# A change to a kernel

A Trainium2 kernel in Tile for eight cores. Each change is traced through the code before it is run; then its result is given, and at the end why.

## The inputs

From the reference program:

~~~python
kernel_name = 'mk_seq_postln_d1_jaxref_r8_9094c1'
~~~

The reference program's inputs, by name, type and shape, before any split over the cores:

~~~text
L0_attn_x: bfloat16 [2, 512, 512]
L0_attn_in_proj_w: bfloat16 [18560, 512]
L0_attn_conv_w: bfloat16 [10240, 1, 4]
L0_attn_conv_b: bfloat16 [10240]
L0_attn_dt_bias: bfloat16 [128]
L0_attn_A_log: bfloat16 [128]
L0_attn_D: bfloat16 [128]
L0_attn_norm_w: bfloat16 [8192]
L0_attn_out_proj_w: bfloat16 [512, 8192]
L0_ffn_lora_A: bfloat16 [8, 16, 512]
L0_ffn_lora_B: bfloat16 [8, 512, 16]
L0_ffn_W: bfloat16 [512, 512]
L0_ffn_bias: bfloat16 [512]
L0_ffn_lora_weights: bfloat16 [8]
~~~

## The kernel

This version passes the check below. Lines that stand in the diff are not repeated here, as marked.

~~~python
import numpy as np
import concourse.bass as bass
import concourse.tile as tile
from concourse import mybir
BF = mybir.dt.bfloat16
F32 = mybir.dt.float32
ALU = mybir.AluOpType
ACT = mybir.ActivationFunctionType
GROUPS = [list(range(8))]
SH = ("core_a", "core_b", "hbm")
# ... lines 11 to 17 stand in the diff
        "L0_attn_A_log": (SH,),
        "L0_attn_D": (SH,),
        "L0_attn_norm_w": (SH,),
        "L0_attn_out_proj_w": (None, SH),
    }
# ... lines 23 to 30 stand in the diff
    isl = t < 3
    iss = (t >= 3) & (t < 6)
    isn = t >= 6
    m = np.zeros((128, 16), np.float32)
    m[:, 0] = -np.isin(t, [1, 2, 4, 5, 7]).astype(np.float32)
    m[:, 1] = -np.isin(t, [2, 5]).astype(np.float32)
    for jj in range(4):
        m[:, 2 + jj] = isl * (j == jj)
# ... lines 39 to 45 stand in the diff
    sp = np.arange(32)
    ml = np.where(((kk[:, None] < 31) & (kk[:, None] < sp[None, :])) | (kk[:, None] == 31), -1e30, 0.0).astype(np.float32)
# ... lines 48 to 54 stand in the diff
    x = ins["L0_attn_x"]
# ... lines 56 to 63 stand in the diff
        wk = es.enter_context(tc.sbuf_pool(name="work", bufs=2))
        ps = es.enter_context(tc.psum_pool(name="ps", bufs=8))
# ... lines 66 to 107 stand in the diff
            for g in range(2):
                nc.gpsimd.dma_start(
# ... lines 110 to 165 stand in the diff
            )
            na = wk.tile([128, 4, 16], F32, name="na", bufs=1)
            nc.vector.scalar_tensor_tensor(out=na[:], in0=r[:], scalar=-1.0, in1=r[:], op0=ALU.mult, op1=ALU.min)
            nc.scalar.activation(na[:], na[:], ACT.Exp)
            nc.scalar.activation(na[:], na[:], ACT.Ln, bias=1.0)
            dt = cp.tile([128, 4, 16], F32, name=f"dt{b}")
            nc.vector.scalar_tensor_tensor(out=dt[:], in0=r[:], scalar=0.0, in1=na[:], op0=ALU.max, op1=ALU.add)
            nc.vector.tensor_scalar(out=dt[:], in0=dt[:], scalar1=100.0, scalar2=0.0, op0=ALU.min, op1=ALU.max)
            ln = wk.tile([128, 4, 16], F32, name="ln", bufs=1)
            nc.vector.tensor_scalar(out=ln[:], in0=dt[:], scalar1=1e-18, scalar2=None, op0=ALU.max)
            nc.scalar.activation(ln[:], ln[:], ACT.Ln)
            dtA = wk.tile([128, 4, 16], F32, name="dtA", bufs=1)
# ... lines 178 to 219 stand in the diff
                nc.vector.tensor_scalar(
# ... lines 221 to 229 stand in the diff
            bks = [bank() for _ in range(4)]
            for i in range(4):
                for q in range(4):
                    nc.tensor.matmul(
                        bks[q][32 * i:32 * i + 32, :].rearrange("p (h l) -> p h l", l=128),
                        mskb[32 * q:32 * q + 32, 0:32],
                        mskb[32 * q:32 * q + 32, 128 - 32 * i:256 - 32 * i].unsqueeze(1).to_broadcast([32, 4, 128]),
                        start=True, stop=False, tile_position=(32 * q, 32 * i), skip_group_check=True,
                    )
            for q in range(4):
                rr = slice(32 * q, 32 * q + 32)
                nc.tensor.matmul(bks[q][:], s["s1"][rr, 128 * z:128 * z + 128], s["mv"][rr, z].rearrange("p j l -> p (j l)"), start=False, stop=True, tile_position=(32 * q, 0), skip_group_check=True)
# ... lines 242 to 249 stand in the diff
            p_ = bank()
            for kt in range(4):
                nc.tensor.matmul(p_[:], lhs(kt), xT[:, kt, 512 * b:512 * b + 512], start=kt == 0, stop=kt == 3)
            k = slot[0] % NP
# ... lines 254 to 265 stand in the diff
            for k in range(4):
                for i in range(4):
                    for j in range(4):
                        nc.tensor.matmul(
                            os_[i][32 * j:32 * j + 32, :],
                            dgw[32 * i:32 * i + 32, 16 * g + 4 * j + k, :],
                            preR[32 * i:32 * i + 32, pres[(b, g, j)], 1 + k:513 + k],
                            start=k == 0, stop=k == 3, tile_position=(32 * i, 32 * j),
                        )
            for i in range(4):
                blk = 4 * g + i
                nc.scalar.activation(xcm[:, blk, bs:bs + 512], os_[i][:], ACT.Silu, bias=smf[:, CB + blk:CB + blk + 1])
                nc.sync.dma_start_transpose(out=xtm[:, b, :, 128 * blk:128 * blk + 128], in_=xcm[:, blk, bs:bs + 512])
        def scale_D(b):
            for blk in range(8):
                sl = xcm[:, blk, 512 * b:512 * b + 512]
                nc.vector.tensor_scalar(out=sl, in0=sl, scalar1=smf[:, DD + blk:DD + blk + 1], scalar2=None, op0=ALU.mult)
        def conv_bc(b):
            bs = 512 * b
            for q, dst in enumerate((bcm, ccm)):
                o_ = bank()
                for k in range(4):
                    nc.tensor.matmul(o_[:], dgb[:, 4 * q + k, :], preR[:, pres[(b, "bc", q)], 1 + k:513 + k], start=k == 0, stop=k == 3)
                nc.scalar.activation(dst[:, bs:bs + 512], o_[:], ACT.Silu, bias=smf[:, CBB + q:CBB + q + 1])
            nc.sync.dma_start_transpose(out=btm[:, b], in_=bcm[:, bs:bs + 512])
        def gate(b, blks):
            bs = 512 * b
            for blk in blks:
                p_ = bank()
                for kt in range(4):
# ... lines 296 to 307 stand in the diff
            e = s["E"][z]
            pS = bank()
            nc.tensor.matmul(pS[:, 0:128], bcm[:, c0:c0 + 128], ccm[:, c0:c0 + 128], start=True, stop=True)
            S = wk.tile([128, 128], BF, name="S")
            nc.scalar.copy(S[:], pS[:, 0:128])
# ... lines 313 to 337 stand in the diff
                o_ = nprev[:, 512 * hf:512 * hf + 512]
# ... lines 339 to 351 stand in the diff
                    blk = 4 * hf + pr
                    for t in range(2):
                        h = 2 * blk + t
                        nc.tensor.matmul(
                            pY[64 * t:64 * t + 64, 128 * pr:128 * pr + 128], xtm[:, b, z, 64 * h:64 * h + 64], M[:, h, :],
                            start=True, stop=z == 0, tile_position=(0, 64 * t),
                        )
                    if z > 0:
                        for t in range(2):
                            h = 2 * blk + t
                            nc.tensor.matmul(
# ... lines 363 to 395 stand in the diff
            mvr = wk.tile([P, 2], F32, name="mvr")
# ... lines 397 to 441 stand in the diff
            for o in range(4):
# ... lines 443 to 544 stand in the diff
~~~

## The check

Each version is built for the chip and then run in the instruction-level simulator with its race detector on. The run must end, and the outputs must be finite and agree with the reference within bounds. A version can fail by a data race, a semaphore race, a deadlock, NaN or inf, wrong values, a read of memory that it has not written, or a refusal by the build. The simulator fills memory that was never written with NaN and refuses most reads of bytes that still belong to an earlier tile. Tile gives a tile its slot at its first write; tiles of one tag take their slots in the order in which the code first writes them, while other ready work may be reordered; a deadlock over slots is found when the kernel is built. The race detector takes semaphore waits and drains, with what follows from them, as order. Queue order serves between TensorE's matmuls and transposes, except in the row-tile case below; on another engine it does not order a compute instruction's write after an earlier compute instruction's read, whatever the distance. It also counts as data races, when nothing orders them, two engines on one PSUM bank and 32-partition quadrant, reads included; two matmuls from different row tiles of one tiling mode into one bank and quadrant; and two Pool instructions in which different Q7 cores both read or both write the same 16 partitions, the cores being counted from each operand's start partition. A wait on an engine's compute instruction covers its earlier compute instructions. Most reads of SBUF or PSUM bytes last written under another tensor's name are refused, padding included.

## Change 1, to the kernel above

~~~diff
--- before.py
+++ after.py
@@ -11,7 +11,9 @@
 NH = 16
 CH = 1024
 NE = 8
-NP = 13
+K1 = 8
+K2 = 10
+NP = 14
 def input_shard_spec():
     return {
         "L0_attn_dt_bias": (SH,),
@@ -23,8 +25,6 @@
 def _consts():
     k = np.arange(128)
     tri = (k[:, None] <= k[None, :]).astype(np.float32)
-    strict = (k[:, None] > k[None, :]).astype(np.float32)
-    ones = np.ones((128, 128), np.float32)
     ident = np.eye(128, dtype=np.float32)
     t = (k % 32) // 4
     j = k % 4
@@ -39,7 +39,6 @@
         m[:, 6 + jj] = (~isl) * (j == jj)
     m[:, 10] = -1.0 * iss + 1.0 * isn
     m[:, 11] = 1.0 * isl
-    m[:, 12] = 1.0 * isn
     i32 = np.zeros((128, 32), np.float32)
     i32[k, k % 32] = 1.0
     kk = k % 32
@@ -48,7 +47,9 @@
     mr = np.zeros((128, 224), np.float32)
     mr[:, 0:96] = (kk == 31)[:, None]
     mr[:, 96:128] = (kk[:, None] == sp[None, :]) & (kk < 31)[:, None]
-    return np.concatenate([tri, strict, ones, ident, i32, m, ml, mr], axis=1)
+    f = np.concatenate([tri, ident, m], axis=1)
+    b = np.concatenate([ident, i32, ml, mr], axis=1).astype(mybir.dt.np(BF))
+    return f, b
 def kernel(tc, ins, outs):
     nc = tc.nc
     out = outs[0]
@@ -56,8 +57,9 @@
     w_in = ins["L0_attn_in_proj_w"]
     conv_w = ins["L0_attn_conv_w"]
     conv_b = ins["L0_attn_conv_b"]
-    cdram = nc.inline_tensor(_consts(), name="ssd_consts")
-    NCST = 128 * 4 + 32 + 16 + 256
+    cf, cb = _consts()
+    cdram = nc.inline_tensor(cf, name="ssd_consts")
+    bdram = nc.inline_tensor(cb, name="ssd_consts_b")
     from contextlib import ExitStack
     with ExitStack() as es:
         cp = es.enter_context(tc.sbuf_pool(name="persist", bufs=1))
@@ -66,42 +68,52 @@
         dr = es.enter_context(tc.tile_pool(name="dram", bufs=1, space=bass.MemoryType.DRAM))
         def bank(dt=F32, cols=512, p=128):
             return ps.tile([p, cols], dt, name="bk", tag="bk")
-        pid = nc.partition_id()
-        cst = cp.tile([128, NCST], F32, name="cst")
-        nc.scalar.dma_start(out=cst[:], in_=cdram[:, :])
-        tri = cst[:, 0:128]
-        strict = cst[:, 128:256]
-        ones = cst[:, 256:384]
-        ident = cst[:, 384:512]
-        i32f = cst[:, 512:544]
-        msk = cst[:, 544:560]
+        def k1(shape, dt, name):
+            return wk.tile(shape, dt, name=name, tag="k1", bufs=K1)
+        def k2(shape, dt, name):
+            return wk.tile(shape, dt, name=name, tag="k2", bufs=K2)
+        es.enter_context(
+            tc.manual_schedule(
+                engines={mybir.EngineType.PE, mybir.EngineType.Activation, mybir.EngineType.DVE, mybir.EngineType.Pool}
+            )
+        )
         xT = cp.tile([128, 4, 1024], BF, name="xT")
         xf = x[:, :, :].flatten_outer_dims()
+        def tload(o, i, eng=None):
+            (eng or nc.sync).dma_start_transpose(out=o, in_=i)
+        tload(xT[:, :, 0:512], xf[0:512, :])
+        pid = nc.partition_id()
         wdtT = cp.tile([128, 4, 16], BF, name="wdtT")
         whP = cp.tile([128, 4, 2, 4, 4, 32], BF, name="whP")
         wgT = cp.tile([128, 4, 1024], BF, name="wgT")
         wbT = cp.tile([128, 4, 128], BF, name="wbT")
         wcT = cp.tile([128, 4, 128], BF, name="wcT")
         wfT = cp.tile([128, 4, 512], BF, name="wfT")
-        def tload(o, i):
-            nc.sync.dma_start_transpose(out=o, in_=i)
         whT = cp.tile([128, 4, 1024], BF, name="whT", tag="wT")
-        def whload(c):
-            tload(whT[:, :, 256 * c:256 * c + 256], w_in[bass.ds(pid * 1024 + (8192 + 256 * c), 256), :])
-        def whperm(g):
-            for kt in range(4):
-                nc.vector.tensor_copy(whP[:, kt, g], whT[:, kt, 512 * g:512 * g + 512].rearrange("p (i j r) -> p j i r", i=4, j=4))
-        tload(xT[:, :, 0:512], xf[0:512, :])
+        cst = cp.tile([128, 272], F32, name="cst")
+        cstb = cp.tile([128, 416], BF, name="cstb")
+        for c in range(4):
+            tload(whT[:, :, 256 * c:256 * c + 256], w_in[bass.ds(pid * 1024 + (8192 + 256 * c), 256), :], nc.scalar)
         tload(wdtT[:], w_in[bass.ds(pid * 16 + 18432, 16), :])
-        whload(0)
-        whload(1)
+        nc.sync.dma_start(out=cst[:], in_=cdram[:, :])
+        nc.sync.dma_start(out=cstb[:], in_=bdram[:, :])
         tload(xT[:, :, 512:1024], xf[512:1024, :])
-        whload(2)
-        whload(3)
         tload(wbT[:], w_in[bass.ds(pid * 128 + 16384, 128), :])
         tload(wcT[:], w_in[bass.ds(pid * 128 + 17408, 128), :])
         for c in range(4):
             tload(wgT[:, :, 256 * c:256 * c + 256], w_in[bass.ds(pid * 1024 + (256 * c), 256), :])
+        tri = cst[:, 0:128]
+        ident = cst[:, 128:256]
+        msk = cst[:, 256:272]
+        identb = cstb[:, 0:128]
+        i32b = cstb[:, 128:160]
+        mskb = cstb[:, 160:416]
+        def whperm(g):
+            for kt in range(4):
+                nc.vector.tensor_copy(whP[:, kt, g], whT[:, kt, 512 * g:512 * g + 512].rearrange("p (i j r) -> p j i r", i=4, j=4))
+        hb = cp.tile([128, 32], BF, name="hb")
+        nc.gpsimd.dma_start(out=hb[:, 0:16], in_=ins["L0_attn_dt_bias"][:].partition_broadcast(128))
+        nc.gpsimd.dma_start(out=hb[:, 16:32], in_=ins["L0_attn_A_log"][:].partition_broadcast(128))
         sm = cp.tile([128, 66], BF, name="sm")
         CB, DD, NW, WP, CBB, WB = 0, 8, 16, 24, 56, 58
         for i in range(4):
@@ -110,56 +122,60 @@
                     out=sm[32 * i:32 * i + 32, WP + 16 * g:WP + 16 * g + 16].rearrange("r (j k) -> r j k", k=4),
                     in_=conv_w[bass.ds(pid * 1024 + (512 * g + 128 * i), 128), 0, :].rearrange("(j r) k -> r j k", r=32),
                 )
-        nc.scalar.dma_start(out=sm[:, CB:CB + 8], in_=conv_b[bass.ds(pid * 1024, 1024)].rearrange("(b p) -> p b", p=128), allow_slow_non_contiguous=True)
+        for q, base in enumerate((8192, 9216)):
+            nc.gpsimd.dma_start(out=sm[:, CBB + q:CBB + q + 1], in_=conv_b[bass.ds(pid * 128 + base, 128)].unsqueeze(1), allow_slow_non_contiguous=True)
+            nc.gpsimd.dma_start(out=sm[:, WB + 4 * q:WB + 4 * q + 4], in_=conv_w[bass.ds(pid * 128 + base, 128), 0, :])
+        nc.gpsimd.dma_start(out=sm[:, CB:CB + 8], in_=conv_b[bass.ds(pid * 1024, 1024)].rearrange("(b p) -> p b", p=128), allow_slow_non_contiguous=True)
         for h in range(2):
-            nc.scalar.dma_start(
+            nc.gpsimd.dma_start(
                 out=sm[64 * h:64 * h + 64, DD:DD + 8],
                 in_=ins["L0_attn_D"][:].rearrange("(b t) -> t b", t=2)[h, :].partition_broadcast(64),
                 allow_slow_non_contiguous=True,
             )
-        nc.scalar.dma_start(out=sm[:, NW:NW + 8], in_=ins["L0_attn_norm_w"][:].rearrange("(b p) -> p b", p=128), allow_slow_non_contiguous=True)
-        for q, base in enumerate((8192, 9216)):
-            nc.scalar.dma_start(out=sm[:, CBB + q:CBB + q + 1], in_=conv_b[bass.ds(pid * 128 + base, 128)].unsqueeze(1), allow_slow_non_contiguous=True)
-            nc.scalar.dma_start(out=sm[:, WB + 4 * q:WB + 4 * q + 4], in_=conv_w[bass.ds(pid * 128 + base, 128), 0, :])
-        smf = cp.tile([128, 66], F32, name="smf")
-        nc.vector.tensor_copy(smf[:], sm[:])
-        hb = cp.tile([128, 32], BF, name="hb")
-        nc.gpsimd.dma_start(out=hb[:, 0:16], in_=ins["L0_attn_dt_bias"][:].partition_broadcast(128))
-        nc.gpsimd.dma_start(out=hb[:, 16:32], in_=ins["L0_attn_A_log"][:].partition_broadcast(128))
+        nc.gpsimd.dma_start(out=sm[:, NW:NW + 8], in_=ins["L0_attn_norm_w"][:].rearrange("(b p) -> p b", p=128), allow_slow_non_contiguous=True)
+        preR = cp.tile([128, NP, 516], BF, name="preR")
+        nc.vector.memset(preR[:, :, 0:4], 0.0)
+        onesb = cp.tile([128, 128], BF, name="onesb")
+        nc.vector.memset(onesb[:], 1.0)
+        onesf = cp.tile([128, 128], F32, name="onesf")
+        nc.vector.memset(onesf[:], 1.0)
+        strict = cp.tile([128, 128], F32, name="strict")
         expA = cp.tile([128, 16], F32, name="expA")
         nc.scalar.preload_act_table_set("natural_log_exp_and_others")
         nc.scalar.activation(expA[:], hb[:, 16:32], ACT.Exp)
-        identb = cp.tile([128, 128], BF, name="identb")
-        nc.vector.tensor_copy(identb[:], ident)
-        i32b = cp.tile([128, 32], BF, name="i32b")
-        nc.vector.tensor_copy(i32b[:], i32f)
-        mskb = cp.tile([128, 256], BF, name="mskb")
-        nc.vector.tensor_copy(mskb[:], cst[:, 560:816])
+        smf = cp.tile([128, 66], F32, name="smf")
         dgw = cp.tile([128, 32, 32], BF, name="dgw")
-        nc.vector.tensor_tensor(
-            out=dgw[:],
-            in0=i32b[:].unsqueeze(1).to_broadcast([128, 32, 32]),
-            in1=sm[:, WP:WP + 32].unsqueeze(2).to_broadcast([128, 32, 32]),
-            op=ALU.mult,
-        )
         dgb = cp.tile([128, 8, 128], BF, name="dgb")
-        for q in range(8):
-            nc.vector.tensor_scalar(out=dgb[:, q, :], in0=identb[:], scalar1=smf[:, WB + q:WB + q + 1], scalar2=None, op0=ALU.mult)
+        def conv_consts():
+            nc.vector.tensor_copy(smf[:], sm[:])
+            nc.vector.tensor_tensor(
+                out=dgw[:],
+                in0=i32b.unsqueeze(1).to_broadcast([128, 32, 32]),
+                in1=sm[:, WP:WP + 32].unsqueeze(2).to_broadcast([128, 32, 32]),
+                op=ALU.mult,
+            )
+            for q in range(8):
+                nc.vector.tensor_scalar(out=dgb[:, q, :], in0=identb, scalar1=smf[:, WB + q:WB + q + 1], scalar2=None, op0=ALU.mult)
         xcm = cp.tile([128, 8, 1024], BF, name="xcm")
         xtm = cp.tile([128, 2, 4, 1024], BF, name="xtm")
         sg = cp.tile([128, 8, 1024], BF, name="sg")
         bcm = cp.tile([128, 1024], BF, name="bcm")
         ccm = cp.tile([128, 1024], BF, name="ccm")
         btm = cp.tile([128, 2, 4, 128], BF, name="btm")
-        dram_eA = [dr.tile([4, 16, 128], BF, name=f"eAd{b}") for b in range(2)]
+        dram_eA = [dr.tile([16, 512], BF, name=f"eAd{b}") for b in range(2)]
         st = {}
-        def dt_path(b):
+        def dt_a(b):
+            s = st[b] = dict(E={})
             pd = bank()
             for z in range(4):
                 for kt in range(4):
                     nc.tensor.matmul(
                         pd[:, 16 * z:16 * z + 16], xT[:, kt, 512 * b + 128 * z:512 * b + 128 * z + 128], wdtT[:, kt, :], start=kt == 0, stop=kt == 3
                     )
+            arep = k2([128, 16, 8, 4], F32, "arep")
+            lrep = k2([128, 16, 8, 4], F32, "lrep")
+            nc.vector.memset(arep[:, :, 6:8, :], 0.0)
+            nc.vector.memset(lrep[:, :, 0:6, :], 0.0)
             r = wk.tile([128, 4, 16], F32, name="r", bufs=1)
             nc.vector.tensor_tensor(
                 out=r[:], in0=pd[:, 0:64].rearrange("p (z h) -> p z h", h=16), in1=hb[:, 0:16].unsqueeze(1).to_broadcast([128, 4, 16]), op=ALU.add
@@ -178,42 +194,38 @@
             nc.vector.scalar_tensor_tensor(
                 out=dtA[:], in0=dt[:], scalar=-1.0, in1=expA[:].unsqueeze(1).to_broadcast([128, 4, 16]), op0=ALU.mult, op1=ALU.mult
             )
-            arep = wk.tile([128, 16, 8, 4], F32, name="arep", bufs=1)
-            lrep = wk.tile([128, 16, 8, 4], F32, name="lrep", bufs=1)
-            nc.vector.memset(arep[:, :, 6:8, :], 0.0)
-            nc.gpsimd.memset(lrep[:, :, 0:6, :], 0.0)
             nc.vector.tensor_copy(arep[:, :, 0:6, :], dtA[:].rearrange("p z (q j) -> p (z q) j", j=4).unsqueeze(2).to_broadcast([128, 16, 6, 4]))
             nc.vector.tensor_copy(lrep[:, :, 6:8, :], ln[:].rearrange("p z (q j) -> p (z q) j", j=4).unsqueeze(2).to_broadcast([128, 16, 2, 4]))
+            s.update(dt=dt, dtA=dtA, arep=arep, lrep=lrep)
+        def dt_b1(b):
+            s = st[b]
             pv = bank()
-            af = arep[:].rearrange("p a t j -> p (a t j)")
-            lf = lrep[:].rearrange("p a t j -> p (a t j)")
+            af = s["arep"][:].rearrange("p a t j -> p (a t j)")
+            lf = s["lrep"][:].rearrange("p a t j -> p (a t j)")
             for z in range(4):
                 nc.tensor.matmul(pv[:, 128 * z:128 * z + 128], af[:, 128 * z:128 * z + 128], tri, start=True, stop=False)
                 nc.tensor.matmul(pv[:, 128 * z:128 * z + 128], lf[:, 128 * z:128 * z + 128], ident, start=False, stop=True)
             pw = bank()
-            dtAf = dtA[:].rearrange("p z h -> p (z h)")
-            nc.tensor.matmul(pw[:, 0:64], strict, dtAf, start=True, stop=True)
-            nc.tensor.matmul(pw[:, 64:128], ones, dtAf, start=True, stop=True)
+            dtAf = s["dtA"][:].rearrange("p z h -> p (z h)")
+            nc.tensor.matmul(pw[:, 0:64], strict[:], dtAf, start=True, stop=True)
+            nc.tensor.matmul(pw[:, 64:128], onesf[:], dtAf, start=True, stop=True)
+            ear = k1([128, 512], BF, "ear")
+            nc.scalar.activation(ear[:], pv[:], ACT.Exp)
+            for q in range(4):
+                nc.sync.dma_start(out=dram_eA[b][4 * q:4 * q + 4, :], in_=ear[32 * q:32 * q + 4, :])
             ew = wk.tile([128, 128], F32, name="ew", bufs=1)
             nc.scalar.activation(ew[:], pw[:, 0:128], ACT.Exp)
-            w = cp.tile([128, 4, 16], BF, name=f"w{b}")
-            nc.vector.tensor_tensor(out=w[:], in0=ew[:, 0:64].rearrange("p (z h) -> p z h", h=16), in1=dt[:], op=ALU.mult)
-            dcy = cp.tile([128, 4, 16], F32, name=f"dcy{b}")
-            nc.vector.tensor_copy(dcy[:], ew[:, 64:128].rearrange("p (z h) -> p z h", h=16))
-            ear = wk.tile([128, 512], BF, name="ear", bufs=1)
-            nc.scalar.activation(ear[:], pv[:], ACT.Exp)
-            for q in range(4):
-                nc.scalar.dma_start(
-                    out=dram_eA[b][:, 4 * q:4 * q + 4, :].rearrange("z h l -> h z l"),
-                    in_=ear[32 * q:32 * q + 4, :].rearrange("h (z l) -> h z l", l=128),
-                )
-            hi = wk.tile([128, 512], BF, name="hi", bufs=1)
+            s.update(pv=pv, ew=ew)
+        def dt_b2(b):
+            s = st[b]
+            pv, ew = s["pv"], s["ew"]
+            hi = k1([128, 512], BF, "hi")
             nc.vector.tensor_copy(hi[:], pv[:])
-            r1 = wk.tile([128, 512], F32, name="r1", bufs=1)
+            r1 = k2([128, 512], F32, "r1")
             nc.vector.scalar_tensor_tensor(out=r1[:], in0=hi[:], scalar=msk[:, 0:1], in1=pv[:], op0=ALU.mult, op1=ALU.add)
-            mid = wk.tile([128, 512], BF, name="mid", bufs=1)
+            mid = k1([128, 512], BF, "mid")
             nc.vector.tensor_copy(mid[:], r1[:])
-            val = wk.tile([128, 512], BF, name="val", bufs=1)
+            val = k1([128, 512], BF, "val")
             nc.vector.scalar_tensor_tensor(out=val[:], in0=mid[:], scalar=msk[:, 1:2], in1=r1[:], op0=ALU.mult, op1=ALU.add)
             mv = wk.tile([128, 4, 4, 128], BF, name=f"mv{b}", tag="eab")
             for jj in range(4):
@@ -221,9 +233,13 @@
                     out=mv[:, :, jj, :], in0=val[:].rearrange("p (z l) -> p z l", l=128),
                     scalar1=msk[:, 2 + jj:3 + jj], scalar2=msk[:, 6 + jj:7 + jj], op0=ALU.mult, op1=ALU.add,
                 )
-            s1 = cp.tile([128, 512], BF, name=f"s1{b}")
+            s1 = k1([128, 512], BF, "s1")
             nc.vector.tensor_scalar(out=s1[:], in0=val[:], scalar1=msk[:, 10:11], scalar2=msk[:, 11:12], op0=ALU.mult, op1=ALU.add)
-            st[b] = dict(w=w, dcy=dcy, mv=mv, s1=s1, E={})
+            w = cp.tile([128, 4, 16], BF, name=f"w{b}")
+            nc.vector.tensor_tensor(out=w[:], in0=ew[:, 0:64].rearrange("p (z h) -> p z h", h=16), in1=s["dt"][:], op=ALU.mult)
+            dcy = cp.tile([128, 4, 16], F32, name=f"dcy{b}")
+            nc.vector.tensor_copy(dcy[:], ew[:, 64:128].rearrange("p (z h) -> p z h", h=16))
+            s.update(w=w, dcy=dcy, mv=mv, s1=s1)
         def decay(b, z):
             s = st[b]
             e = wk.tile([128, 16, 128], BF, name="e", bufs=NE)
@@ -242,8 +258,6 @@
             for q in range(4):
                 nc.scalar.activation(e[:, 4 * q:4 * q + 4, :], bks[q][:].rearrange("p (h l) -> p h l", l=128), ACT.Exp)
             s["E"][z] = e
-        preR = cp.tile([128, NP, 516], BF, name="preR")
-        nc.gpsimd.memset(preR[:, :, 0:4], 0.0)
         slot = [0]
         pres = {}
         def proj(key, lhs, b):
@@ -254,12 +268,10 @@
             slot[0] += 1
             nc.vector.tensor_copy(preR[:, k, 4:516], p_[:])
             pres[key] = k
-        def proj_x(b, g):
-            for j in range(4):
-                proj((b, g, j), lambda kt: whP[:, kt, g, j].rearrange("p i r -> p (i r)"), b)
-        def proj_bc(b):
-            for q, wt in enumerate((wbT, wcT)):
-                proj((b, "bc", q), lambda kt: wt[:, kt, :], b)
+        def proj_x(b, g, j):
+            proj((b, g, j), lambda kt: whP[:, kt, g, j].rearrange("p i r -> p (i r)"), b)
+        def proj_bc(b, q):
+            proj((b, "bc", q), lambda kt: (wbT, wcT)[q][:, kt, :], b)
         def conv_x(b, g):
             bs = 512 * b
             os_ = [bank() for _ in range(4)]
@@ -296,12 +308,12 @@
                     nc.tensor.matmul(p_[:], wgT[:, kt, 128 * blk:128 * blk + 128], xT[:, kt, bs:bs + 512], start=kt == 0, stop=kt == 3)
                 nc.scalar.activation(sg[:, blk, bs:bs + 512], p_[:], ACT.Silu)
         recvA = cp.tile([64, 512], BF, name="recvA")
-        recvB = cp.tile([48, 512], BF, name="recvB")
-        recvC = cp.tile([16, 512], BF, name="recvC")
+        recvB = cp.tile([32, 512], BF, name="recvB")
+        recvC = cp.tile([32, 512], BF, name="recvC")
         def rslot(b, z):
             if b == 0:
                 return recvA[16 * z:16 * z + 16, :]
-            return recvC[:] if z == 3 else recvB[16 * z:16 * z + 16, :]
+            return (recvC if z >= 2 else recvB)[16 * (z % 2):16 * (z % 2) + 16, :]
         def prep(b, z):
             s = st[b]
             c0 = 512 * b + 128 * z
@@ -313,25 +325,20 @@
             nc.vector.tensor_tensor(out=e[:], in0=e[:], in1=S[:].unsqueeze(1).to_broadcast([128, 16, 128]), op=ALU.mult)
             if z > 0:
                 eab = wk.tile([128, 16, 128], BF, name="eab", tag="eab")
-                nc.sync.dma_start(out=eab[:].rearrange("p h l -> p (h l)"), in_=dram_eA[b][z].rearrange("h l -> (h l)").partition_broadcast(128))
+                nc.sync.dma_start(out=eab[:], in_=dram_eA[b][:, 128 * z:128 * z + 128].partition_broadcast(128))
                 nc.vector.tensor_tensor(out=eab[:], in0=eab[:], in1=ccm[:, c0:c0 + 128].unsqueeze(1).to_broadcast([128, 16, 128]), op=ALU.mult)
                 s["C", z] = eab
-            if z < 3:
-                xs = wk.tile([128, 16, 64], BF, name="xs")
-                nc.gpsimd.tensor_tensor(
-                    out=xs[:], in0=xtm[:, b, z, :].rearrange("p (h c) -> p h c", c=64), in1=s["w"][:, z, :].unsqueeze(2).to_broadcast([128, 16, 64]), op=ALU.mult
-                )
-                s["xs", z] = xs
+        def mkxs(b, z):
+            s = st[b]
+            xs = k2([128, 16, 64], BF, "xs")
+            nc.gpsimd.tensor_tensor(
+                out=xs[:], in0=xtm[:, b, z, :].rearrange("p (h c) -> p h c", c=64), in1=s["w"][:, z, :].unsqueeze(2).to_broadcast([128, 16, 64]), op=ALU.mult
+            )
+            s["xs", z] = xs
         def state(b, z):
             s = st[b]
-            nprev = wk.tile([128, 1024], BF, name="prev")
+            nprev = k2([128, 1024], BF, "prev")
             xs = s["xs", z]
-            if z > 0:
-                prev = s["prev", z]
-                tmp = wk.tile([128, 16, 64], BF, name="ptmp", bufs=1)
-                nc.gpsimd.tensor_tensor(
-                    out=tmp[:], in0=prev[:].rearrange("p (h c) -> p h c", c=64), in1=s["dcy"][:, z, :].unsqueeze(2).to_broadcast([128, 16, 64]), op=ALU.mult
-                )
             for hf in range(2):
                 pst = bank()
                 nc.tensor.matmul(pst[:], btm[:, b, z, :], xs[:, 8 * hf:8 * hf + 8, :].rearrange("p h c -> p (h c)"), start=True, stop=True)
@@ -339,13 +346,19 @@
                 if z == 0:
                     nc.scalar.copy(o_, pst[:])
                 else:
-                    nc.vector.tensor_tensor(out=o_, in0=pst[:], in1=tmp[:, 8 * hf:8 * hf + 8, :].rearrange("p h c -> p (h c)"), op=ALU.add)
+                    nc.vector.tensor_tensor(out=o_, in0=pst[:], in1=s["tmp"][:, 8 * hf:8 * hf + 8, :].rearrange("p h c -> p (h c)"), op=ALU.add)
             s["prev", z + 1] = nprev
+            if z < 2:
+                tmp = k2([128, 16, 64], BF, "ptmp")
+                nc.gpsimd.tensor_tensor(
+                    out=tmp[:], in0=nprev[:].rearrange("p (h c) -> p h c", c=64), in1=s["dcy"][:, z + 1, :].unsqueeze(2).to_broadcast([128, 16, 64]), op=ALU.mult
+                )
+                s["tmp"] = tmp
         def yg(b, z):
             s = st[b]
             c0 = 512 * b + 128 * z
             M = s["E"][z]
-            g = wk.tile([128, 8, 128], BF, name="g")
+            g = k2([128, 8, 128], BF, "g")
             for hf in range(2):
                 pY = bank()
                 for pr in range(4):
@@ -363,33 +376,40 @@
                                 pY[64 * t:64 * t + 64, 128 * pr:128 * pr + 128], s["prev", z][:, 64 * h:64 * h + 64], s["C", z][:, h, :],
                                 start=False, stop=True, tile_position=(0, 64 * t),
                             )
-                y = wk.tile([128, 4, 128], BF, name="y")
+                y = k1([128, 4, 128], BF, "y")
                 nc.vector.tensor_tensor(out=y[:], in0=pY[:].rearrange("p (a l) -> p a l", l=128), in1=xcm[:, 4 * hf:4 * hf + 4, c0:c0 + 128], op=ALU.add)
                 nc.vector.tensor_tensor(out=g[:, 4 * hf:4 * hf + 4, :], in0=y[:], in1=sg[:, 4 * hf:4 * hf + 4, c0:c0 + 128], op=ALU.mult)
-            g2 = wk.tile([128, 8, 128], BF, name="g2", bufs=1)
-            nc.scalar.activation(g2[:], g[:], ACT.Square)
-            s["g", z] = (g, g2)
+            s["g", z] = g
+        def sq(b, z):
+            g2 = k2([128, 8, 128], BF, "g2")
+            nc.scalar.activation(g2[:], st[b]["g", z][:], ACT.Square)
+            st[b]["g2", z] = g2
         def outp(b, z):
-            g, g2 = st[b]["g", z]
+            g, g2 = st[b]["g", z], st[b]["g2", z]
+            po = bank()
+            for blk in range(4):
+                nc.tensor.matmul(po[:], g[:, blk, :], woT[:, blk, :], start=blk == 0, stop=False)
             pq = bank()
             for blk in range(8):
                 nc.tensor.matmul(pq[:, 0:1], g2[:, blk, :], onesb[:, 0:1], start=blk == 0, stop=blk == 7)
+            for blk in range(4, 8):
+                nc.tensor.matmul(po[:], g[:, blk, :], woT[:, blk, :], start=False, stop=blk == 7)
             rs = wk.tile([128, 1], F32, name="rs")
             nc.vector.tensor_scalar(out=rs[:], in0=pq[:, 0:1], scalar1=1.0 / 1024.0, scalar2=1e-5, op0=ALU.mult, op1=ALU.add)
-            nc.gpsimd.tensor_tensor(out=rs[:], in0=rs[:], in1=mhalf[:], op=ALU.pow)
-            po = bank()
-            for blk in range(8):
-                nc.tensor.matmul(po[:], g[:, blk, :], woT[:, blk, :], start=blk == 0, stop=blk == 7)
-            part = wk.tile([128, 512], BF, name="part", bufs=4)
+            nc.scalar.activation(rs[:], rs[:], ACT.Ln)
+            nc.scalar.activation(rs[:], rs[:], ACT.Exp, scale=-0.5)
+            part = wk.tile([128, 512], BF, name="part", bufs=6)
             nc.scalar.activation(part[:], po[:], ACT.Copy, scale=rs[:, 0:1])
             st[b]["part", z] = part
-        def reduce(b, z):
-            part = st[b]["part", z]
-            ro = rslot(b, z)
-            with tc.collective(replica_groups=GROUPS, shared_outs=[ro], shared_ins=[part[:]], sems=1) as cc:
+        def reduce(*bz):
+            ros = [rslot(*k) for k in bz]
+            parts = [st[b]["part", z] for b, z in bz]
+            with tc.collective(replica_groups=GROUPS, shared_outs=ros, shared_ins=[p[:] for p in parts], sems=1) as cc:
                 (sem,) = cc.sems
-                inc = cc.remote_dma_broadcast_einops(ro, part[:], remote_sem=sem, reduce="R (S p) n -> S p n", op=ALU.add)
-                cc.wait_inc(sem, inc, acquire=[ro], acquire_for_writing=[part[:]])
+                inc = 0
+                for ro, part in zip(ros, parts):
+                    inc += cc.remote_dma_broadcast_einops(ro, part[:], remote_sem=sem, reduce="R (S p) n -> S p n", op=ALU.add)
+                cc.wait_inc(sem, inc, acquire=ros, acquire_for_writing=[p[:] for p in parts])
         def layernorm(src, dst, P):
             bst = wk.tile([P, 6], F32, name="bst")
             nc.vector.bn_stats(bst[:], src)
@@ -397,45 +417,46 @@
             nc.vector.bn_aggr(mvr[:], bst[:])
             rstd = wk.tile([P, 1], F32, name="rstd")
             nc.vector.tensor_scalar(out=rstd[:], in0=mvr[:, 1:2], scalar1=1e-5, scalar2=None, op0=ALU.add)
-            nc.gpsimd.tensor_tensor(out=rstd[:], in0=rstd[:], in1=mhalf[0:P, :], op=ALU.pow)
+            nc.scalar.activation(rstd[:], rstd[:], ACT.Ln)
+            nc.scalar.activation(rstd[:], rstd[:], ACT.Exp, scale=-0.5)
             nc.vector.tensor_scalar(out=dst, in0=src, scalar1=mvr[:, 0:1], scalar2=rstd[:, 0:1], op0=ALU.subtract, op1=ALU.mult)
-        PARTS = [(recvA, 64, 0, 0), (recvB, 48, 1, 0), (recvC, 16, 1, 3)]
+        PARTS = [(recvA, 64, 0, 0), (recvB, 32, 1, 0), (recvC, 32, 1, 2)]
         every = [dr.tile([8, P, 512], BF, name=f"every{i}") for i, (_, P, _, _) in enumerate(PARTS)]
         xres = []
         def final(i):
             rc, P, b, z0 = PARTS[i]
-            v = wk.tile([P, 512], F32, name="v", bufs=1)
+            v = k2([P, 512], F32, "v")
             nc.vector.tensor_tensor(out=v[:], in0=rc[:], in1=xres[i][:], op=ALU.add)
-            x1 = wk.tile([P, 512], BF, name="x1", bufs=1)
+            x1 = k1([P, 512], BF, "x1")
             layernorm(v[:], x1[:], P)
             pt = bank(BF, 512)
             for kt in range(4):
                 nc.tensor.transpose(pt[:, P * kt:P * kt + P], x1[:, 128 * kt:128 * kt + 128], identb[0:P, 0:P])
-            x1T = wk.tile([128, 4 * P], BF, name="x1T", bufs=1)
+            x1T = k1([128, 4 * P], BF, "x1T")
             nc.vector.tensor_copy(x1T[:], pt[:, 0:4 * P])
             pf = bank()
             nc.tensor.matmul(pf[0:P, :], onesb[0:1, 0:P], biasr[0:1, :], start=True, stop=False)
             for kt in range(4):
                 nc.tensor.matmul(pf[0:P, :], x1T[:, P * kt:P * kt + P], wfT[:, kt, :], start=False, stop=kt == 3)
-            v2 = wk.tile([P, 512], F32, name="v", bufs=1)
+            v2 = k2([P, 512], F32, "v2")
             nc.vector.tensor_tensor(out=v2[:], in0=pf[0:P, :], in1=x1[:], op=ALU.add)
-            y = wk.tile([P, 512], BF, name="yo", bufs=1)
+            y = k1([P, 512], BF, "yo")
             layernorm(v2[:], y[:], P)
             with tc.collective(replica_groups=GROUPS, shared_outs=[every[i][:]], sems=1) as cc:
                 (sem,) = cc.sems
                 inc = cc.remote_dma_broadcast_einops(every[i][:], y[:], remote_sem=sem, repeat="R p f -> S R p f")
                 cc.wait_inc(sem, inc, acquire=[every[i][:]])
-            for z in range(P // 16):
-                nc.sync.dma_start(
-                    out=out[b, 128 * (z0 + z):128 * (z0 + z) + 128, :].rearrange("(r p) f -> r p f", p=16), in_=every[i][:, 16 * z:16 * z + 16, :]
-                )
+            nc.sync.dma_start(
+                out=out[b, 128 * z0:128 * z0 + 8 * P, :].rearrange("(z r p) f -> r z (p f)", p=16, r=8),
+                in_=every[i][:, :, :].rearrange("r (z p) f -> r z (p f)", p=16),
+            )
         def late_loads():
             for i, (_, P, b, z0) in enumerate(PARTS):
                 t_ = cp.tile([P, 512], BF, name=f"xres{i}")
                 for z in range(P // 16):
                     nc.gpsimd.dma_start(out=t_[16 * z:16 * z + 16, :], in_=xf[bass.ds(pid * 16 + (512 * b + 128 * (z0 + z)), 16), :])
                 xres.append(t_)
-        def ffn_weights():
+        def ffn_loads():
             loA = cp.tile([128, 512], BF, name="loA")
             nc.gpsimd.dma_start(out=loA[:], in_=ins["L0_ffn_lora_A"][:, :, :].flatten_outer_dims())
             loB = cp.tile([128, 4, 8, 16], BF, name="loB")
@@ -443,102 +464,143 @@
                 nc.gpsimd.dma_start(out=loB[:, o], in_=ins["L0_ffn_lora_B"][:, 128 * o:128 * o + 128, :].rearrange("n o r -> o n r"))
             lwb = cp.tile([128, 8], BF, name="lwb")
             nc.gpsimd.dma_start(out=lwb[:], in_=ins["L0_ffn_lora_weights"][:].partition_broadcast(128))
-            loBc = wk.tile([128, 4, 8, 16], BF, name="loBc", bufs=1)
+            biasr = cp.tile([1, 512], BF, name="biasr")
+            nc.gpsimd.dma_start(out=biasr[:], in_=ins["L0_ffn_bias"][:].unsqueeze(0))
+            return loA, loB, lwb, biasr
+        def ffn_weights():
+            loBc = k1([128, 4, 8, 16], BF, "loBc")
             for o in range(4):
                 nc.vector.scalar_tensor_tensor(
                     out=loBc[:, o], in0=loB[:, o], scalar=2.0, in1=lwb[:].unsqueeze(2).to_broadcast([128, 8, 16]), op0=ALU.mult, op1=ALU.mult
                 )
             plo = bank(BF, 512)
             for o in range(4):
-                nc.tensor.transpose(plo[:, 128 * o:128 * o + 128], loBc[:, o].rearrange("p n r -> p (n r)"), identb[:])
-            loBT = wk.tile([128, 512], BF, name="loBT", bufs=1)
+                nc.tensor.transpose(plo[:, 128 * o:128 * o + 128], loBc[:, o].rearrange("p n r -> p (n r)"), identb)
+            loBT = k1([128, 512], BF, "loBT")
             nc.vector.tensor_copy(loBT[:], plo[:])
             for kt in range(4):
                 pwf = bank()
                 nc.tensor.matmul(pwf[:], loA[:, 128 * kt:128 * kt + 128], loBT[:], start=True, stop=True)
                 nc.vector.tensor_tensor(out=wfT[:, kt, :], in0=pwf[:], in1=wfT[:, kt, :], op=ALU.add)
-        onesb = cp.tile([128, 128], BF, name="onesb")
-        nc.vector.memset(onesb[:], 1.0)
-        mhalf = cp.tile([128, 1], F32, name="mhalf")
-        nc.vector.memset(mhalf[:], -0.5)
-        with tc.manual_schedule(engines={mybir.EngineType.Activation}):
-            dt_path(0)
-            whperm(0)
-            proj_x(0, 0)
-            dt_path(1)
-            whperm(1)
-            woT = cp.tile([128, 8, 512], BF, name="woT", tag="wT")
-            tload(woT[:], ins["L0_attn_out_proj_w"][:, :])
-            tload(wfT[:], ins["L0_ffn_W"][:, :])
-            proj_x(0, 1)
-            for z in range(4):
-                decay(0, z)
-            proj_bc(0)
-            for z in range(NE - 4):
-                decay(1, z)
-            nc.scalar.preload_act_table_set("silu_and_others")
-            conv_x(0, 0)
-            proj_x(1, 0)
-            conv_x(0, 1)
-            proj_x(1, 1)
-            conv_bc(0)
-            proj_bc(1)
-            scale_D(0)
-            gate(0, range(8))
-            conv_x(1, 0)
-            conv_x(1, 1)
-            conv_bc(1)
-            scale_D(1)
+        def gates(b, *blks):
+            gate(b, blks)
+        whperm(0)
+        dt_a(0)
+        nc.vector.tensor_scalar(out=strict[:], in0=tri, scalar1=-1.0, scalar2=1.0, op0=ALU.mult, op1=ALU.add)
+        proj_x(0, 0, 0)
+        proj_x(0, 0, 1)
+        dt_b1(0)
+        whperm(1)
+        woT = cp.tile([128, 8, 512], BF, name="woT", tag="wT")
+        tload(woT[:], ins["L0_attn_out_proj_w"][:, :])
+        tload(wfT[:], ins["L0_ffn_W"][:, :])
+        proj_x(0, 0, 2)
+        dt_b2(0)
+        proj_x(0, 0, 3)
+        dt_a(1)
+        decay(0, 0)
+        proj_x(0, 1, 0)
+        dt_b1(1)
+        proj_x(0, 1, 1)
+        decay(0, 1)
+        proj_x(0, 1, 2)
+        dt_b2(1)
+        proj_x(0, 1, 3)
+        decay(0, 2)
+        proj_bc(0, 0)
+        conv_consts()
+        proj_bc(0, 1)
+        decay(0, 3)
         late_loads()
-        biasr = cp.tile([1, 512], BF, name="biasr")
-        nc.gpsimd.dma_start(out=biasr[:], in_=ins["L0_ffn_bias"][:].unsqueeze(0))
+        loA, loB, lwb, biasr = ffn_loads()
+        proj_x(1, 0, 0)
+        decay(1, 0)
+        proj_x(1, 0, 1)
+        decay(1, 1)
+        proj_x(1, 0, 2)
+        decay(1, 2)
+        proj_x(1, 0, 3)
+        decay(1, 3)
+        nc.scalar.preload_act_table_set("silu_and_others")
+        conv_x(0, 0)
+        proj_x(1, 1, 0)
+        proj_x(1, 1, 1)
+        conv_x(0, 1)
+        proj_x(1, 1, 2)
+        proj_x(1, 1, 3)
+        conv_bc(0)
+        proj_bc(1, 0)
+        proj_bc(1, 1)
         for blk in range(8):
             nc.vector.tensor_scalar(out=woT[:, blk, :], in0=woT[:, blk, :], scalar1=smf[:, NW + blk:NW + blk + 1], scalar2=None, op0=ALU.mult)
+        gates(0, 0, 1)
+        conv_x(1, 0)
+        gates(0, 2, 3)
+        conv_x(1, 1)
+        ffn_weights()
+        gates(0, 4, 5)
+        conv_bc(1)
+        scale_D(0)
+        gates(0, 6, 7)
+        mkxs(0, 0)
+        mkxs(0, 1)
+        prep(0, 0)
+        gates(1, 0)
+        prep(0, 1)
+        gates(1, 1)
+        yg(0, 0)
+        state(0, 0)
+        scale_D(1)
         for rc, P, _, _ in PARTS:
             nc.gpsimd.tensor_copy(rc[:, 0:8], xtm[0:P, 1, 3, :].rearrange("p (k c) -> p k c", c=128)[:, :, 0])
             nc.gpsimd.tensor_copy(rc[:, 8:9], btm[0:P, 1, 3, 0:1])
-        prep(0, 0)
-        prep(0, 1)
-        yg(0, 0)
-        state(0, 0)
-        gate(1, range(0, 3))
+        gates(1, 2)
         prep(0, 2)
+        mkxs(0, 2)
+        gates(1, 3, 4)
         yg(0, 1)
         state(0, 1)
-        outp(0, 0)
-        gate(1, range(3, 6))
+        gates(1, 5)
         prep(0, 3)
+        gates(1, 6)
         yg(0, 2)
         state(0, 2)
+        mkxs(1, 0)
+        gates(1, 7)
+        nc.scalar.preload_act_table_set("natural_log_exp_and_others")
+        sq(0, 0)
+        prep(1, 0)
+        outp(0, 0)
+        sq(0, 1)
+        yg(0, 3)
+        mkxs(1, 1)
+        prep(1, 1)
         outp(0, 1)
-        reduce(0, 0)
-        gate(1, range(6, 8))
-        prep(1, 0)
-        yg(0, 3)
-        outp(0, 2)
-        reduce(0, 1)
-        prep(1, 1)
+        sq(0, 2)
         yg(1, 0)
         state(1, 0)
-        outp(0, 3)
-        reduce(0, 2)
-        ffn_weights()
+        mkxs(1, 2)
+        outp(0, 2)
+        sq(0, 3)
         prep(1, 2)
         yg(1, 1)
         state(1, 1)
-        outp(1, 0)
-        reduce(0, 3)
+        outp(0, 3)
+        sq(1, 0)
+        reduce((0, 0), (0, 1), (0, 2), (0, 3))
         prep(1, 3)
         yg(1, 2)
         state(1, 2)
+        outp(1, 0)
+        sq(1, 1)
+        yg(1, 3)
         outp(1, 1)
-        reduce(1, 0)
-        yg(1, 3)
+        sq(1, 2)
+        final(0)
         outp(1, 2)
-        reduce(1, 1)
-        final(0)
+        sq(1, 3)
+        reduce((1, 0), (1, 1))
         outp(1, 3)
-        reduce(1, 2)
-        reduce(1, 3)
+        reduce((1, 2), (1, 3))
         final(1)
         final(2)
~~~

### Trace

1. The diff, hunk by hunk.
- Constants: K1=8, K2=10, NP 13 to 14. `_consts` drops `strict`, `ones` and mask column 12, and returns an fp32 and a bf16 array.
- Setup: tags `k1` and `k2`; `manual_schedule` over PE, Activation, DVE and Pool; `whT` transposes move to `nc.scalar`; `strict` and `onesf` are built on DVE; small loads move to `nc.gpsimd`.
- `dt_path` becomes `dt_a`, `dt_b1`, `dt_b2`; `dram_eA` becomes [16,512].
- `proj_x` and `proj_bc` emit one projection each; recvB and recvC become 32 rows each.
- `prep` loses `xs` to `mkxs`; `state` makes its product for z+1; `yg` loses the square to `sq`.
- `outp` interleaves two groups; the power becomes Ln then Exp; `part` gets 6 slots; `reduce` takes several pairs.
- `final`: new tags, one output DMA. `ffn_loads` is split off. The main order is rewritten.

2. Constant layout. fp32: 128+128+16 = 272, equal to `cst`. bf16: 128 + 32 + ml 32 + mr 224 = 416, equal to `cstb`. `mskb = cstb[:, 160:416]` has 256 columns, and `mskb[:, 128-32i:256-32i]` stays inside for i=0..3. `strict` is tri*(-1)+1, which is 1 where k > l, the old matrix. It is written before `dt_b1(0)`. The printed uses of `msk` reach column 11 at most.

3. Names. `mhalf`, `ones` and `i32f` have no remaining printed use. `onesb` and `onesf` are memset early. `smf` is first written in `conv_consts()`, ahead of `conv_x(0, 0)` and the `woT` scaling. `biasr`, `loA`, `loB`, `lwb` are assigned in the kernel's scope before `ffn_weights()` and `final(0)`.

4. Do the transposes on SP and ACT overlap? The Trainium skill's "DMA: Bandwidth & Descriptors" says two streams in flight corrupt each other without the earlier one's full completion. The builder serializes transposes across streams, so xT, then whT on ACT, then wdtT on SP are chained. Nothing on ACT ahead of them waits for SP's later work.

5. preR slots, k = slot % 14. (0,0,j): 0-3. (0,1,j): 4-7. bc0: 8, 9. (1,0,j): 10-13. Then `conv_x(0,0)` reads 0-3, and (1,1,0..1) take 0, 1. `conv_x(0,1)` reads 4-7, and (1,1,2..3) take 2, 3. `conv_bc(0)` reads 8, 9. bc1 takes numbers 18 and 19, slots 4 and 5, already read. `conv_x(1,0)` reads 10-13, `conv_x(1,1)` 0-3, `conv_bc(1)` 4, 5. With 13 slots, (1,0,3) would have overwritten slot 0 too early; 14 is exact. Zero columns 0:4 are never overwritten.

6. Can tag `k2` deadlock now that four engines are in fixed order? First writes: arep0, lrep0, r1, arep1, lrep1, r1, xs00, xs01, g00, prev, ptmp, xs02, g01, prev, ptmp, g02, prev, xs10, g2_00. Strict rotation by ten would put g2_00 (19th) on g00 (9th), which `sq(0,0)` itself reads. Slots come from a free pool, however, so the live count decides. At `sq(0,0)` the live ones are g00, g01, g02, the third prev, xs10: five, plus g2_00 makes six.

7. The busiest stretch of `k2`. After `mkxs(1,1)`: g01, g02, xs10, g2_01, g03, xs11. `outp(0,1)` frees two; g2_02, g10, prev and tmp come and xs10 goes; xs12 comes. `outp(0,2)` frees g02 and g2_02, leaving g03, xs11, g10, prev, tmp, xs12. With g2_03, g11 and the next prev it is at most nine; that prev's matmuls follow `yg(1,1)`, which frees the old one. The next tmp follows the last read of the old tmp and xs11. The count never has to exceed ten. `final(0)` meets only a few live tiles.

8. Tag `k1`. At `dt_b2(1)`: s1_0, ear1, hi1, mid1, val1, s1_1, at most six, beside an ear0 waiting only on its stores. Later y, loBc, loBT, x1, x1T and yo are short-lived. No cycle.

9. Tag `eab`, two slots: mv0, mv1, eab01, eab02, eab03, eab11, eab12, eab13. eab01 needs mv0, last read in `decay(0,3)`. eab02 needs mv1, last read in `decay(1,3)`. eab03 is in `prep(0,3)`, after `yg(0,1)`. eab11 follows `yg(0,2)`, eab12 follows `yg(0,3)`, eab13 follows `yg(1,1)`. `e` has eight slots for eight tiles.

10. PSUM slots: pv stays live from `dt_b1(1)` to `dt_b2(1)`, across one projection, four decay banks and another projection. With pw this gives eight tiles even if none were released, and the next comes after `dt_b2(1)`. `outp` interleaves groups po and pq; the skill's "PSUM — Partial Sum Buffer" warns that a second `first_mm` in one bank clears the first group's bits, but two live `bank()` tiles are in different banks. Row tiles still write their own `os_[i]` or `bks[q]`.

11. DRAM decay table. The store puts ear[32q+j, 128z+l] at row 4q+j. The load takes `[:, 128*z:128*z+128]` broadcast to [128,16,128], matching `eab[:]`. Head order is unchanged.

12. `state`: before, tmp was prev[z]*dcy[z] in step z. Now step z makes nprev*dcy[z+1] for z<2, so steps 1 and 2 find `s["tmp"]`. xs exists for z=0..2. `yg(b,3)` uses prev from `state(b,2)`. `scale_D(0)` precedes `yg(0,0)`, `scale_D(1)` precedes `yg(1,0)`, and both follow the tracked transposes that read unscaled xcm.

13. rs: exp(-0.5*ln(v)) equals v^-0.5, and v ≥ 1e-5 keeps Ln finite. The last Silu is `gates(1, 7)`, ahead of the preload of the set holding both Ln and Exp. The decays' Exps all precede the silu preload.

14. `reduce`: recvA at 16z; (1,0),(1,1) in recvB rows 0, 16; (1,2),(1,3) in recvC. PARTS gives z0=0 and 2. The one wait asks for the sum of all increments, so no partial set meets it. The seventh part, in `outp(1,2)`, needs a slot from the first reduce, placed earlier. rc's first writes read xtm and btm of batch 1, after all their transposes. How the collective treats several outputs is not printed.

15. Output DMA: row 128*(z0+z)+16r+p in out against every[r, 16z+p]; P=64 gives 512 rows and z=0..3, P=32 gives 256 rows. Each (p f) run is contiguous. The shapes agree as [8, P/16, 8192].

16. Space: k1 8 KiB and k2 20 KiB replace more than 30 KiB of separate buffers; part adds 2 KiB and preR about 1 KiB. The growth is not positive.

17. No fault was found. The riskiest new access is the slot reuse of `k2` at g2_00 under four fixed queues, closed by the free pool and a live count of six. Next comes the four-way `reduce`, closed by `inc +=` with a single wait. The forecast is that the version passes, with the remaining doubt on builder behaviour over slots and multi-output collectives.

Verdict before the run: it passes the check (chance of passing: 75 in 100).

### Result

The version passed the check.

## Why change 1 passed

A near version read memory that it had not written, or went out of bounds:

~~~text
concourse.bass_interp.WorkerFailure: Worker process crashed during simulation: 1 (exit code 1), 2 (exit code 1), 3 (exit code 1), 4 (exit code 1), 5 (exit code 1), 6 (exit code 1), 7 (exit code 1), 8 (exit code 1)
Worker 1 raised ValueError: ear_252: access pattern [[16384, 4], [1, 2048]] at element offset 0, with 2-byte elements, spans bytes [0, 4096) of each partition, counted from the tensor's first byte there, but the tensor's bytes there are [0, 1024). On trn2 a run past the end does not wrap into the next partition: it lands on whatever is allocated after the tensor in the same one. Keep the access inside the tensor, or allocate one tensor that covers the whole range
[cut]
~~~

From that version to this one:

~~~diff
--- before.py
+++ after.py
@@ -212,7 +212,6 @@
             ear = k1([128, 512], BF, "ear")
             nc.scalar.activation(ear[:], pv[:], ACT.Exp)
-            nc.sync.dma_start(
-                out=dram_eA[b][:, :].rearrange("(q h) l -> q h l", h=4), in_=ear[:].rearrange("(q t) l -> q t l", t=32)[:, 0:4, :]
-            )
+            for q in range(4):
+                nc.sync.dma_start(out=dram_eA[b][4 * q:4 * q + 4, :], in_=ear[32 * q:32 * q + 4, :])
             ew = wk.tile([128, 128], F32, name="ew", bufs=1)
             nc.scalar.activation(ew[:], pw[:, 0:128], ACT.Exp)
~~~

The most fragile place is the store of the decay rows. Four groups of four partitions, starting at 0, 32, 64 and 96, must leave `ear`. This version writes `for q in range(4):` with `in_=ear[32 * q:32 * q + 4, :]`. Dim 0 of each pattern then steps one row over 4 partitions, and each row reads its own 512 bf16 values, 1024 bytes.

The near version used one DMA with `ear[:].rearrange("(q t) l -> q t l", t=32)[:, 0:4, :]`. There q becomes dim 0, and t becomes a later dim that steps one row. The message shows the merged result, `[[16384, 4], [1, 2048]]`: 32 × 512 = 16384, and 4 × 512 = 2048 elements, or 4096 bytes in a tensor that holds 1024 per partition.

The deciding rule is that a DMA takes an SBUF operand's partition from dim 0 only, and later steps run along that same partition. The Trainium skill's pages on SBUF and on DMA state it, and the message agrees. By those pages the near form would read whatever lies after `ear` on a chip as well (that kernel was not run there). The kernel before this change also looped over q with `ear[32 * q:32 * q + 4, :]`, which protected it.

The trace in hindsight. The forecast was right. Step 11 came closest to the deciding place: it mapped `ear[32q+j, 128z+l]` to row 4q+j correctly, but never asked whether the source reaches its partitions through dim 0, which is what the near version got wrong. Step 17 instead ranked slot reuse in `k2` as the riskiest access. Its count recomputes: five live tiles at `sq(0,0)`, six with g2_00, at most nine at the later peak. The pass settles the open doubts about slots under the fixed queues and about a collective with several outputs, in the build and simulator only. Steps 6 and 14 leaned on builder behaviour that the printed lines do not show. Step 3 spoke only for printed uses.

To carry over. When per-group DMAs out of SBUF are rewritten or merged, write out the SBUF-side pattern: only dim 0 may step partitions, and the later dims must stay inside one partition's row of the tensor.
